# A change to a kernel

A Trainium2 kernel in raw Bass. Each change is traced through the code before it is run; then its result is given, and at the end why.

## The inputs

From the reference program:

~~~python
kernel_name = 'mk_gnn_ffn_d2_gnn_r8_1ed52c'
~~~

The reference program's inputs, by name, type and shape:

~~~text
x: float32 [6250, 256]
src: int32 [106250]
dst: int32 [106250]
edge_weight: float32 [106250]
L0_gnn_W6: float32 [256, 256]
L0_gnn_b6: float32 [256]
L0_gnn_W7: float32 [256, 256]
L0_gnn_b7: float32 [256]
L0_gnn_Wp: float32 [256, 256]
L0_gnn_bp: float32 [256]
L0_ffn_Wr: float32 [256, 8]
L0_ffn_br: float32 [8]
L0_ffn_W1: float32 [8, 256, 512]
L0_ffn_b1: float32 [8, 512]
L0_ffn_W2: float32 [8, 512, 256]
L0_ffn_b2: float32 [8, 256]
L0_ffn_gamma: float32 [256]
L0_ffn_beta: float32 [256]
L1_gnn_W1: float32 [256, 256]
L1_gnn_b1: float32 [256]
L1_gnn_W2: float32 [256, 256]
L1_gnn_b2: float32 [256]
L1_ffn_gate_w: float32 [256, 8]
L1_ffn_gate_b: float32 [8]
L1_ffn_w1: float32 [8, 256, 1024]
L1_ffn_b1: float32 [8, 1024]
L1_ffn_w2: float32 [8, 1024, 256]
L1_ffn_b2: float32 [8, 256]
~~~

## The kernel

This version passes the check below. Parts that the changes do not touch are left out, as marked.

~~~python
import concourse.bass as bass
from concourse import mybir
from contextlib import ExitStack
N = 6250
D = 256
NE = 106250
P = 128
NT = -(-N // P)
NP = NT * P
LAST = N - (NT - 1) * P
U = 7
VR = 4
RL = 4 * U
GROUPS = ((0, 2), (2, 4), (4, 5), (5, 6), (6, 7))
NI = NT // U
KC = D // P
ROW1 = D + 4
Q = 4
RS_ = 8
PX = (NT - 1) * D // (Q * ROW1)
ROUND = RS_ + PX
PXT = -(-PX * Q * ROW1 // D)
NB = -(-NE // (P * P))
NC = -(-(-(-NE // P)) // 16) * 16
NGR = NC // Q
AHEAD = 4
BEHIND = 5
W = 64
LOW = 64
HIGH = NP // LOW
NPW = NP + W
# ... lines 32 to 36 left out
NG = -(-NE // (P * P)) * P // Q
BK = 4
# ... lines 39 to 44 left out
LASTR = CAP - (RB - 1) * P
HALF = (CAP + 1) // 2
DUMP = E1 * CAP
CLEAR = -(-DUMP // (16 * P))
# ... lines 49 to 54 stand in the diff
    def __init__(self, sem, base=0):
        self.sem, self.base, self.k, self.i, self.per = sem, base, 0, None, 0
    def tell(self, ins, n=1):
# ... lines 58 to 60 left out
    def now(self, back=0):
        v = self.base + self.k - back
# ... lines 63 to 71 left out
def gnn_ffn(nc, x, src, dst, edge_weight, W6, b6, W7, b7, Wp, bp, Wr, br, W1a, b1a, W2a, b2a, gamma, beta,
            G1, g1, G2, g2, gate_w, gate_b, w1, b1, w2, b2, out):
    f32, i32, u32, i16, bf16 = (mybir.dt.float32, mybir.dt.int32, mybir.dt.uint32, mybir.dt.int16, mybir.dt.bfloat16)
    ALU, ACT, AX, ENG = mybir.AluOpType, mybir.ActivationFunctionType, mybir.AxisListType, mybir.EngineType
    def ts(t, w):
        return bass.ds(t * w, w)
# ... lines 78 to 80 left out
    tab2 = nc.dram_tensor("tab2", [NP, D], f32).ap()
# ... lines 82 to 89 left out
    with ctx:
        def sb(name, shape, dt=f32):
            return ctx.enter_context(nc.sbuf_tensor(name, shape, dt))
        def sem(name):
            return ctx.enter_context(nc.semaphore(name))
        X = sb("X", [P, NT * D])
        ACC = sb("ACC", [P, (NT + 1) * D])
        WORK = sb("WORK", [P, 14912])
# ... lines 98 to 101 left out
        XIN = sb("XIN", [P, U * D])
        XT = sb("XT", [P, U * D])
        WA = sb("WA", [P, KC * D])
        WBC = sb("WBC", [P, 2 * KC * D])
        BA = sb("BA", [P, D])
        BB = sb("BB", [P, D])
        BC = sb("BC", [P, D])
        GAM = sb("GAM", [P, D])
        BET = sb("BET", [P, D])
        IDN = sb("IDN", [P, P])
# ... lines 112 to 118 stand in the diff
        IOTA = sb("IOTA", [P, P], i16)
        VALID = sb("VALID", [P, NT])
        MV = sb("MV", [P, NT * 2])
        RS = sb("RS", [P, NT])
        SD = sb("SD", [P, NT])
        DINV = sb("DINV", [P, NT])
# ... lines 125 to 144 left out
        ZERO = sb("ZERO", [P, 1])
# ... lines 146 to 157 left out
        PSA = ctx.enter_context(nc.psum_tensor("PSA", [P, 8 * 512], f32))
        PS = [PSA[:, b * 512:(b + 1) * 512] for b in range(8)]
# ... lines 160 to 188 left out
        SEL = [v[:, k * Q * P:(k + 1) * Q * P] for v, n in ((XIN, 3), (XT, 2)) for k in range(n)]
# ... lines 190 to 197 left out
        EXF = XIN[0:1, 2 * NG:3 * NG + 1]
        SPT = XIN[0:1, 2 * EC - NG:2 * EC].bitcast(i32)
        INT, PART = XIN[:, 0:EC].bitcast(i32), XT[:, 0:EC]
        TT = WORK[:, 0:2 * U * D]
        TU = WORK[:, 2 * U * D:3 * U * D]
        H7T = [WORK[:, 5376 + k * KC * GT:5376 + (k + 1) * KC * GT] for k in range(2)]
        HID = [XIN, XT]
        RUN, RSM = [XIN[:, k * D:(k + 1) * D] for k in range(2)], XIN[:, 2 * D:2 * D + NT]
# ... lines 206 to 211 stand in the diff
        XT0 = WORK[:, 4096:4096 + KC * GT]
        H0 = WORK[:, 5888:5888 + 2 * FC0 * GT]
        B2P = ACC[:, 0:2 * D]
        H1 = WORK[:, 0:FC1 * CAP]
        XT1 = WORK[:, 7824:7824 + KC * CAP]
        YS = WORK[:, 9780:9780 + 2 * RB * D]
        W1L = ACC[:, 0:2 * KC * F1]
        W2L = ACC[:, 4096:4096 + 2 * FC1 * D]
# ... lines 220 to 239 left out
        s_pad, s_const = sem("pads_set"), sem("constants_ready")
        s_x, s_e, s_w, s_par = sem("x_loaded"), sem("edges_loaded"), sem("weights_loaded"), sem("parameters_loaded")
# ... lines 242 to 247 left out
        s_deg, s_cnt, s_root = sem("degrees_ready"), sem("counts_ready"), sem("count_roots_ready")
# ... lines 249 to 252 left out
        s_dost, s_accz, s_zf = sem("degree_column_stored"), sem("sums_cleared"), sem("slots_cleared")
# ... lines 254 to 257 left out
        s_mm, s_od, s_stg = sem("product_ready"), sem("product_taken"), sem("tile_stored")
        s_st = [sem(f"stores_of_batch_{k}") for k in range(2)]
        s_put = sem("tile_staged")
        s_free, s_tick = sem("groups_summed"), sem("ticks")
        s_row = [sem(f"rows_gathered_{q}") for q in range(RS_)]
        s_rx = [sem(f"first_rows_gathered_{q}") for q in range(PX)]
        s_sel, s_mx = sem("selection_ready"), sem("selection_more")
        s_p, s_pe = sem("sums_ready"), sem("sums_more")
        s_vx, s_sums = sem("further_window_steps"), sem("layer_summed")
        s_ri, s_rr = sem("wide_group_indices"), sem("wide_group_rows")
        s_rp, s_rs = sem("wide_group_products"), sem("wide_group_roots")
# ... lines 269 to 275 stand in the diff
        s_nrv = sem("length_scales_ready")
        s_tt, s_ft = sem("sums_transposed"), sem("transposed_sums_copied")
        s_mean, s_rl, s_e1, s_x1 = sem("mean_ready"), sem("route_logits"), sem("exp_input"), sem("exp_done")
# ... lines 279 to 300 left out
        TAB1, TAB2, TAB3, TAB4 = range(4)
# ... lines 302 to 315 left out
        def wait_rows(engine, layer, g):
            if in_x(layer, g):
                engine.wait_ge(s_rx[slot_of(layer, g)], 16 * Q * (g // ROUND + 1))
            else:
                engine.wait_ge(s_row[slot_of(layer, g)], 16 * Q * (turn_of(layer, g) // RS_ + 1))
# ... lines 321 to 324 left out
        def by_block(v):
            return v.rearrange("p (c n) -> p c n", c=KC)
        def window_count(engine, g):
            return nc.values_load_multi_w_load_instructions(
                EXTRA[0:1, bass.ds(g, 1)], engines=(engine,), min_val=0, max_val=NP // W,
                skip_runtime_bounds_check_because="a count of windows of nodes")[1][0]
        def stage(t):
            s = t % (2 * U)
            return TT[:, s * D:(s + 1) * D]
        def sums(t):
# ... lines 335 to 340 stand in the diff
            return PS[t % BK][:, 0:D]
        def slot_6(t):
            return PS[t % 3][:, 0:DG]
        def slot_n(n):
            return PS[4 + n % 2][:, 0:D]
        def slot_g(n):
            return PS[6][:, n * EM:(n + 1) * EM]
        def gate_of(j):
            return PS[3]
        def counts_of(v, j):
            first, end = GROUPS[j]
# ... lines 352 to 372 left out
        def _(sp):
# ... lines 374 to 382 left out
            def store_table(k, tab):
                for i in range(NI):
                    b = i % 2
                    for u in range(U):
                        t = U * i + u
# ... lines 388 to 397 stand in the diff
            sp.dma_start(WA[:, :].rearrange("p (k d) -> p k d", k=KC),
                         W6.rearrange("(k p) d -> p k d", p=P)).then_inc(s_w, 16)
            for sb_t, dr in ((BA, b6), (BC, bp), (GAM, gamma), (BET, beta)):
                sp.dma_start(sb_t[:, :], dr.rearrange("(a d) -> a d", a=1).to_broadcast([P, D])).then_inc(s_par, 16)
            sp.dma_start(GBS[:, :], gate_b.rearrange("(a d) -> a d", a=1).to_broadcast([P, E1])).then_inc(s_par, 16)
            sp.dma_start(WRS[:, :].rearrange("p (k e) -> p k e", k=KC),
                         Wr.rearrange("(k p) e -> p k e", p=P)).then_inc(s_par, 16)
            sp.dma_start(GWS[:, :].rearrange("p (k e) -> p k e", k=KC)[:, :, 0:E1],
                         gate_w.rearrange("(k p) e -> p k e", p=P)).then_inc(s_par, 16)
            sp.dma_start(SM[0:1, 8:8 + E0], br.rearrange("(a e) -> a e", a=1)).then_inc(s_par, 16)
            with nc.allow_non_contiguous_dma(reason="256 elements, once"):
                sp.dma_start(B7C[:, :], b7.rearrange("(c p) -> p c", p=P)).then_inc(s_par, 16)
            store_table(TAB1, tab1)
            sp.wait_ge(s_deg, 1)
            sp.dma_start(tab1_v[:, :, D:ROW1], DOX[:, :].rearrange("p (h c) -> p h c", c=4)).then_inc(s_dost, 16)
            sp.wait_ge(s_const, 14)
            for k in range(CLEAR):
                sp.dma_start(slots_x[k * 16 * P:(k + 1) * 16 * P, :].rearrange("(t p) d -> p t d", p=P),
                             FILL[:, :].rearrange("p (a d) -> p a d", a=1).to_broadcast([P, 16, ROW1])).then_inc(s_zf, 16)
# ... lines 417 to 420 left out
            sp.wait_ge(s_din, 1)
            sp.dma_start(degrees_d, DEGROW[:, 0:NP]).then_inc(s_cst, 16)
            sp.wait_ge(s_cst, 16)
# ... lines 424 to 437 stand in the diff
                skip_runtime_bounds_check_because="an argmax over the experts")
            for k, e in enumerate(chosen):
                sp.dma_start(W1S[:, k * KC * F0:(k + 1) * KC * F0].rearrange("p (k f) -> p k f", k=KC),
# ... lines 441 to 444 left out
            for k, e in enumerate(chosen):
                sp.dma_start(W2S[:, k * FC0 * D:(k + 1) * FC0 * D].rearrange("p (k f) -> p k f", k=FC0),
                             W2a[bass.ds(e, 1), :, :].rearrange("e (k p) f -> p (e k) f", p=P)).then_inc(s_fl, 16)
                sp.dma_start(B2P[:, k * D:(k + 1) * D], b2a[bass.ds(e, 1), :].to_broadcast([P, D])).then_inc(s_fl, 16)
# ... lines 449 to 451 left out
            for sb_t, dr in ((BA, g1), (BB, g2)):
                sp.dma_start(sb_t[:, :], dr.rearrange("(a d) -> a d", a=1).to_broadcast([P, D])).then_inc(s_w2, 16)
            store_table(TAB3, tab3)
            store_table(TAB4, tab4)
            def load_expert(e):
# ... lines 457 to 461 left out
                sp.dma_start(B2L[k][:, :], b2[e:e + 1, :].to_broadcast([P, D])).then_inc(s_lw[k], 16)
# ... lines 463 to 470 left out
            sp.wait_ge(s_tt, 4 * NT)
# ... lines 472 to 486 left out
        def _(po):
            for tile, value in ((IDN, 0.0), (ONE, 1.0), (EPSL, EPS_LN), (EPSD, EPS_DEG), (ZERO, 0.0), (VALID, 1.0)):
                po.memset(tile[:, :], value).then_inc(s_const, 1)
            po.memset(FILL[:, 0:D], 0.0).then_inc(s_const, 1)
            po.memset(FILL[:, D:ROW1], float(N)).then_inc(s_const, 1)
            po.memset(DIB_END, 0.0).then_inc(s_const, 1)
            po.memset(GWS[:, :].rearrange("p (k e) -> p k e", k=KC)[:, :, E1:EM], -1.0 / D).then_inc(s_const, 1)
            po.iota(IOTA[:, :], pattern=[[1, P]], base=0, channel_multiplier=0).then_inc(s_const, 1)
            po.wait_ge(s_const, 11)
            po.affine_select(out=IDN[:, :], in_=IDN[:, :], compare_op=ALU.not_equal, fill=1.0, base=0,
                             pattern=[[-1, P]], channel_multiplier=1).then_inc(s_const, 1)
            po.affine_select(out=TRI[:, :], in_=FILL[:, 0:P], compare_op=ALU.is_ge, fill=-1.0, base=0,
# ... lines 499 to 504 stand in the diff
                    if layer == 0 and g == ROUND:
                        po.wait_ge(s_din, 1)
                        po.memset(SDG, 0.0).then_inc(s_sz, 1)
                    if in_x(layer, g):
                        if g >= ROUND:
                            po.wait_ge(s_free, 4 + g - ROUND + 1)
                    elif m >= RS_:
                        po.wait_ge(s_free, 4 + group_of_turn(m - RS_) + 1)
                    if layer == 0 and 2 <= g < ROUND:
                        po.wait_ge(s_dp, RS_ * (g - 1))
# ... lines 515 to 521 left out
            def hold(semaphore, value):
                po.wait_ge(semaphore, value)
                po.sem_inc(s_tick, 1)
            turn = po.alloc_register("wide_turn")
            po.reg_mov(turn, 1)
            def gather_wide(tab, width):
                with po.If(window_count(ENG.Pool, NG) > 0):
                    with po.Fori(0, NGR) as g:
                        with po.If(window_count(ENG.Pool, g) > 0):
                            hold(s_ri, po.snap(turn))
                            for k in range(Q):
                                po.indirect_dma_start(
                                    out=ROWS[k][:, 0:width], out_offset=None, in_=tab[:, :],
                                    in_offset=bass.IndirectOffsetOnAxis(ap=IDX[:, k:k + 1].bitcast(u32), axis=0))\
                                    .then_inc(s_rr, 16)
                            po.reg_add(turn, turn, 1)
                        po.nop()
# ... lines 539 to 549 stand in the diff
            po.wait_ge(s_es, 1)
            for b in range(NBT):
                if b >= 2:
                    po.wait_ge(s_hp, b - 1)
# ... lines 554 to 557 left out
                last.then_inc(s_hg, 1)
            table_stored(TAB1)
            po.wait_ge(s_dost, 16)
# ... lines 561 to 568 stand in the diff
            gather_edges(2, tab3, D)
            gather_wide(tab3, D)
            table_stored(TAB4)
            po.iota(NIDI.bitcast(i32), pattern=[[P, NT]], base=0, channel_multiplier=1).then_inc(s_nid, 1)
            po.iota(E8I.bitcast(i32), pattern=[[0, NT], [1, E1]], base=0, channel_multiplier=0).then_inc(s_nid, 1)
# ... lines 574 to 608 left out
        def _(pe):
            pe.wait_ge(s_const, 14)
# ... lines 611 to 635 left out
            for g in range(NGR):
                k, n = divmod(g, RS_)
                if not n and k >= 4:
                    pe.wait_ge(s_da, RS_ * (k - 3))
# ... lines 640 to 643 left out
                if n == RS_ - 1:
                    last.then_inc(s_dp, RS_)
            pe.wait_ge(s_span, 1)
            wide = pe.alloc_register("wide_degrees")
            pe.reg_mov(wide, 1)
            with pe.If(window_count(ENG.PE, NG) > 0):
                with pe.Fori(0, NGR) as g:
                    extra = window_count(ENG.PE, g)
                    with pe.If(extra > 0):
                        with pe.Fori(0, extra):
                            pe.wait_ge(s_dmx, pe.snap(wide))
                            degree_sums(PS[1][0:2, 0:W], EWX, SDG).then_inc(s_dpe, 1)
# ... lines 656 to 659 left out
            more, turn = pe.alloc_register("more_windows"), pe.alloc_register("wide_rows")
# ... lines 661 to 677 left out
            def gate_node(n):
                if n < NT + KC:
                    pe.wait_ge(s_lc, n + 1)
                for c in range(KC):
                    last = pe.matmul(slot_g(n), XG[n % 2][:, c * P:(c + 1) * P] if n < NT + KC else ONE[:, :],
                                     GWS[:, c * EM:(c + 1) * EM], start=(c == 0), stop=(c == KC - 1))
                last.then_inc(s_gate, 1)
            def gate_step(g):
                n, turn = divmod(g, 3)
                if turn == 1 and n < NT + KC:
# ... lines 688 to 693 stand in the diff
                    if layer == 0:
                        pe.wait_ge(s_scl, g + 1)
                    else:
                        pe.wait_ge(s_sel, NGR * (layer - 1) + g + 1)
# ... lines 698 to 704 stand in the diff
                            pe.wait_ge(s_rr, pe.snap(turn))
                            pe.nop()
                            pe.reg_add(turn, turn, 16 * Q)
                            with pe.Fori(0, extra):
                                pe.wait_ge(s_mx, pe.snap(more))
# ... lines 710 to 715 stand in the diff
                if t >= turned(n):
                    pe.wait_ge(s_ft, NT * n + t - turned(n) + 1)
                for c in range(KC):
                    last = pe.transpose(slot_f(t, n)[:, c * P:(c + 1) * P], sums(t)[:, c * P:(c + 1) * P], IDN[:, :])
                last.then_inc(s_tt, 1)
            def tile_products(w, used, taken, n):
                for t in range(BK - 1):
                    turn_sums(t, n)
                for t in range(NT):
                    if t + BK - 1 < NT:
                        turn_sums(t + BK - 1, n)
                    pe.wait_ge(s_ft, NT * n + t + 1)
                    if t >= BK:
                        pe.wait_ge(taken, t - BK + 1)
                    for c in range(KC):
                        last = pe.matmul(slot_p(t), FT[t % BK][:, c * P:(c + 1) * P], w[:, c * D:(c + 1) * D],
# ... lines 732 to 740 stand in the diff
                for n in range(4 * i, 4 * i + 4):
                    hf, fo = n // 2 % 2, n % 2
                    if n >= 3:
                        pe.wait_ge(s_h7, n - 2)
                    for c in range(KC):
                        last = pe.matmul(PS[n % 3][:, 0:GT // 2], WB[:, c * D + fo * P:c * D + (fo + 1) * P],
# ... lines 747 to 776 left out
            pe.wait_ge(s_par, 144)
# ... lines 778 to 823 left out
            pe.matmul(PS[7][:, 0:2], ONE[0:1, :], SM[0:1, 120:122], start=True, stop=True).then_inc(s_wabp, 1)
# ... lines 825 to 847 left out
            for t in range(NT):
                if t + BK - 1 < NT:
                    turn_sums(t + BK - 1, 3)
                pe.wait_ge(s_ft, NT * 3 + t + 1)
# ... lines 852 to 908 left out
        def _(ac):
# ... lines 910 to 913 left out
            ac.dma_start(X[:, 0:full * D].rearrange("p (t d) -> p t d", d=D),
                         x[0:full * P, :].rearrange("(t p) d -> p t d", p=P)).then_inc(s_x, 16)
            ac.dma_start(X[0:LAST, full * D:NT * D], x[full * P:N, :]).then_inc(s_x, 16)
            ac.wait_ge(s_const, 14)
# ... lines 918 to 922 left out
            def normalise_first(t):
                if t >= 2 * U and t % U == 0:
                    ac.wait_ge(s_stg, t - U)
                ac.activation(stage(t), X[:, t * D:(t + 1) * D], ACT.Identity, bias=NMR[:, t:t + 1],
                              scale=RS[:, t:t + 1]).then_inc(s_put, 1)
# ... lines 928 to 953 left out
            def scale_selection(g):
                ac.wait_ge(s_nm, g + 1)
                for j in range(Q):
                    part = SEL[g % NS][:, j * P:(j + 1) * P]
                    last = ac.activation(part, part, ACT.Copy, scale=NRM[:, Q * g + j:Q * g + j + 1])
                last.then_inc(s_scl, 1)
# ... lines 960 to 965 stand in the diff
                scale_selection(g)
            for g in range(NGR):
                if g + 3 < NGR:
# ... lines 969 to 974 stand in the diff
                with ac.Fori(0, NGR) as g:
                    with ac.If(window_count(ENG.Activation, g) > 0):
                        ac.wait_ge(s_rp, ac.snap(turn))
                        ac.activation(DRT[:, 0:Q], PRD[:, 0:Q], ACT.Sqrt, bias=EPSD[:, :]).then_inc(s_rs, 1)
# ... lines 979 to 999 stand in the diff
                    ac.wait_ge(s_u3, 4 * (i - 1))
                for u in range(U):
                    copy_turned(by_block(SFT[i % 2])[:, :, u * P:(u + 1) * P], U * i + u, 1)
            for i in range(2):
                copy_batch(i)
            for n in range(4 * NI):
# ... lines 1006 to 1009 left out
                ac.activation(H7T[i % 2][:, fo * GT + hf * (GT // 2):fo * GT + (hf + 1) * (GT // 2)],
                              PS[n % 3][:, 0:GT // 2], ACT.Relu, bias=B7C[:, fo:fo + 1]).then_inc(s_h7, 1)
# ... lines 1012 to 1029 left out
            def gelus(i):
                for q in range(NU):
                    fe, hf = q // 2, q % 2
                    ac.wait_ge(s_up, NU * i + q + 1)
                    ac.activation(H0[:, fe * GT + hf * (GT // 2):fe * GT + (hf + 1) * (GT // 2)],
                                  PS[q % 4][:, 0:GT // 2], ACT.Gelu, bias=B1S[:, fe:fe + 1]).then_inc(s_hid, 1)
# ... lines 1036 to 1063 left out
            def stage_scaled(t):
# ... lines 1065 to 1067 left out
                ac.activation(sums(t), HID[i % 2][:, u * D:(u + 1) * D], ACT.Copy, scale=NRV[:, t:t + 1])\
                    .then_inc(s_put, 1)
# ... lines 1070 to 1102 left out
            for n in range(NT + KC):
# ... lines 1104 to 1106 left out
                ac.activation(XG[n % 2], slot_n(n), ACT.Copy).then_inc(s_lc, 1)
            ac.wait_ge(s_gate, NT + KC + 1)
            ac.activation(LG, PS[6][:, 0:NT * EM], ACT.Copy).then_inc(s_lc, 1)
            for c in range(KC):
                ac.activation(WG[:, c * DG + D:(c + 1) * DG], slot_g(NT + c), ACT.Copy).then_inc(s_lc, 1)
            ac.activation(GSUM[:, :], slot_g(NT + KC), ACT.Copy).then_inc(s_lc, 1)
# ... lines 1113 to 1149 left out
        def _(ve):
            def settle():
                ve.wait_ge(s_dv, dve.now())
            def hold(semaphore, value):
                ve.wait_ge(semaphore, value)
                ve.sem_inc(s_tick, 1)
# ... lines 1156 to 1174 left out
            ve.sem_inc(s_free, 4)
# ... lines 1176 to 1181 left out
            ve.tensor_reduce(TEMP[:, NB:2 * NB], df3, AX.X, ALU.max).then_inc(s_meta, 1)
# ... lines 1183 to 1200 left out
            ve.wait_ge(s_const, 14)
# ... lines 1202 to 1224 left out
            for b in range(NBT):
# ... lines 1226 to 1231 left out
                if b == FIRST:
                    ve.wait_ge(s_x, 32)
# ... lines 1234 to 1245 left out
            ve.tensor_copy(DOX[:, :].rearrange("p (h c) -> p h c", c=4)[:, :, 0:1],
                           PS[0][0:LOW, 0:HIGH].rearrange("p (h a) -> p h a", a=1)).then_inc(s_deg, 1)
            ve.wait_ge(s_metal, 16)
            step(ve.tensor_reduce(GMIN, META[:, 0:EC].rearrange("p (g k) -> p g k", k=Q), AX.X, ALU.min))
            step(ve.tensor_reduce(GMAX, META[:, EC:2 * EC].rearrange("p (g k) -> p g k", k=Q), AX.X, ALU.max))
            settle()
            step(ve.tensor_copy(BASE[:, :], GMIN[0:1, :]))
            step(ve.tensor_tensor(EXF[:, 0:NG], GMAX[0:1, :], GMIN[0:1, :], ALU.subtract))
            settle()
            step(ve.tensor_reduce(EXF[:, NG:NG + 1], EXF[:, 0:NG], AX.X, ALU.max))
            dst_4 = DST[:, :].rearrange("p (g k) -> p g k", k=Q)
# ... lines 1257 to 1265 stand in the diff
                ve.reg_mov(r, value)
                return r
            z, zd, zx, zr, zw = (register(name, value) for name, value in (
                ("more_windows", 1), ("more_degrees", 1), ("window_steps", 0), ("wide_turn", 1), ("wide_rows", 16 * Q)))
            zx_next = ve.alloc_register("next_upper_tile")
            zu, zl = ve.alloc_register("upper_tile"), ve.alloc_register("lower_tile")
# ... lines 1272 to 1329 left out
            def chained(ins):
                ins.then_inc(s_vx, 1)
                ve.reg_add(zx, zx, 1)
# ... lines 1333 to 1340 stand in the diff
                            base = a_node(first_node(g))
                            chained(ve.tensor_copy(IDX[:, :], edges(SRC, g)))
                            ve.sem_inc(s_ri, 1)
                            if not layer:
                                wide_norms(g, base, extra)
                            chained(ve.tensor_copy(DRX[:, :], edges(DST, g)))
                            up, low = nc.values_load_multi_w_load_instructions(
                                SPOT[0:1, bass.ds(2 * g, 2)], engines=(ENG.DVE,), min_val=0, max_val=NT * D,
# ... lines 1349 to 1351 left out
                            with ve.Fori(0, extra) as e:
                                chained(ve.tensor_scalar(DRX[:, :], DRX[:, :], float(P), None, ALU.subtract))
                                chained(place(SELX, DRX[:, :]))
                                if layer < 2:
                                    chained(weight_places(SELX, g))
                                ve.sem_inc(s_mx, 1)
                                hold(s_pe, ve.snap(z))
                                ve.reg_add(z, z, 1)
                                ve.reg_add(zu, zu, D)
                                chained(add_half(0, True, a_tile(ve.snap(zl))))
                                chained(add_half(0, False, a_tile(ve.snap(zu))))
                                ve.reg_mov(zx_next, zl)
# ... lines 1364 to 1369 stand in the diff
                d = DIE[:, 0:Q]
                chained(select(SELD, edges(REL, g)))
                chained(degrees_of(DEGS, SELD, base))
                chained(sum_of(d, DEGS))
                chained(ve.tensor_copy(DRX[:, :], edges(REL, g)))
                with ve.Fori(0, extra) as e:
                    chained(ve.tensor_scalar(DRX[:, :], DRX[:, :], float(W), None, ALU.subtract))
                    chained(select(SELD, DRX[:, :]))
# ... lines 1378 to 1383 left out
                ve.sem_inc(s_rp, 1)
# ... lines 1385 to 1398 left out
            def sum_weighted():
# ... lines 1400 to 1417 left out
                for g in range(NGR):
# ... lines 1419 to 1431 left out
                    if n < NGR:
                        step(degrees_of(DEGS, SELD, window_of(n)))
                        step(place(SEL[n % NS], edges(DST, n)))
# ... lines 1435 to 1437 left out
                    step(add_sums(g % 4, spot))
                    settle()
                    if n < NGR:
# ... lines 1441 to 1447 stand in the diff
                        for j in range(Q):
                            c = Q * g + j
                            last = ve.tensor_scalar(SEL[g % NS][:, j * P:(j + 1) * P], PLACES, DST[:, c:c + 1],
                                                    NRM[:, c:c + 1], ALU.is_equal, ALU.mult)
                        last.then_inc(s_sel, 1)
                    else:
                        place(SEL[g % NS], edges(DST, g)).then_inc(s_sel, 1)
                number_places()
                for g in range(AHEAD):
                    load_spots(g)
# ... lines 1458 to 1463 stand in the diff
                        load_spots(g + AHEAD)
                        choose(g + AHEAD)
                    between(g)
                    ve.wait_ge(s_free, 4 + NGR * layer + g + 1)
                wide_groups(layer)
# ... lines 1469 to 1476 left out
            def wide_degrees():
                with ve.If(window_count(ENG.DVE, NG) > 0):
                    with ve.Fori(0, NGR) as g:
                        extra = window_count(ENG.DVE, g)
                        with ve.If(extra > 0):
                            base = a_node(first_node(g))
                            chained(ve.tensor_copy(EWX[:, :], EWO[:, bass.ds(2 * Q * g, 2 * Q)]))
                            chained(ve.tensor_copy(DRX[:, :], edges(REL, g)))
                            with ve.Fori(0, extra) as e:
                                chained(ve.tensor_scalar(DRX[:, :], DRX[:, :], float(W), None, ALU.subtract))
                                chained(select(SDG[:, 0:Q * W], DRX[:, :]))
                                ve.sem_inc(s_dmx, 1)
# ... lines 1489 to 1493 left out
            ve.wait_ge(s_accz, 1)
            for b in range(RS_):
                degree_selection(b).then_inc(s_sd, 1)
            for g in range(NGR):
                k, n = divmod(g, RS_)
                load_window(g)
                if not n:
                    ve.wait_ge(s_dp, g + RS_)
                if g:
                    ve.wait_ge(s_da, g)
                add_degrees(PS[1 + k % 4][0:2, n * W:(n + 1) * W], window_of(g)).then_inc(s_da, 1)
                if n % 2 and g // 2 + RS_ < NGR // 2:
                    degree_selection(g // 2 + RS_).then_inc(s_sd, 1)
            ve.wait_ge(s_da, NGR)
            wide_degrees()
            ve.sem_inc(s_din, 1)
# ... lines 1510 to 1523 left out
            step(ve.tensor_scalar(both[:, :, 1:2], SPT.rearrange("p (g a) -> p g a", a=1), float(D), None, ALU.mult))
# ... lines 1525 to 1527 left out
            step(ve.scalar_tensor_tensor(DST[:, :], PART, float(P), DST[:, :], ALU.mult, ALU.add))
            settle()
            ve.wait_ge(s_dibd, 16)
            sum_weighted()
# ... lines 1532 to 1549 stand in the diff
            def scales_of_rows(i):
                ve.wait_ge(s_sb, NI + i + 1)
                step(ve.reciprocal(RS[:, U * i:U * (i + 1)], SD[:, U * i:U * (i + 1)]))
                settle()
# ... lines 1554 to 1600 left out
            ve.tensor_reduce(NEG, RSM, AX.X, ALU.add).then_inc(s_run, 1)
            ve.wait_ge(s_tot, 1)
            ve.tensor_scalar(MNT[:, :], PS[5][:, 0:KC], 1.0 / N, None, ALU.mult).then_inc(s_mean, 1)
# ... lines 1604 to 1644 left out
            def feed(i):
                for u in range(U):
                    t = U * i + u
                    ve.tensor_scalar(slot(HID[i % 2], u), X[:, t * D:(t + 1) * D], MV[:, 2 * t:2 * t + 1],
                                     RS[:, t:t + 1], ALU.subtract, ALU.mult).then_inc(s_xin, 1)
            feed(0)
            ve.tensor_tensor(row(112), row(111), row(110), ALU.subtract).then_inc(s_e1, 1)
# ... lines 1652 to 1709 left out
            def stage_third(i):
# ... lines 1711 to 1716 left out
                for t in range(U * i, U * (i + 1)):
                    ve.tensor_scalar(sums(t), X[:, t * D:(t + 1) * D], MV[:, 2 * t:2 * t + 1], RSD[:, t:t + 1],
                                     ALU.subtract, ALU.mult).then_inc(s_put, 1)
# ... lines 1720 to 1738 left out
            def begin_node(t):
                if t < NT:
                    x_t = X[:, t * D:(t + 1) * D]
                    ve.scalar_tensor_tensor(x_t, x_t, OPR[:, t:t + 1], BB[:, :], ALU.mult, ALU.add).then_inc(s_xn, 1)
            ve.wait_ge(s_put, NT * (TAB3 + 1))
            sum_edges(2, begin_node)
            def copy_turned(t):
                ve.wait_ge(s_tt, 2 * NT + t + 1)
                if t >= BK:
                    ve.wait_ge(s_u5, t - BK + 1)
                ve.tensor_copy(FT[t % BK], slot_f(t, 2)).then_inc(s_ft, 1)
            def hidden(t):
                i, u = t // U, t % U
                if i >= 2:
                    ve.wait_ge(s_put, NT * TAB4 + t - 2 * U + 1)
# ... lines 1754 to 1756 left out
            def length_scales(i):
# ... lines 1758 to 1763 left out
                ve.tensor_tensor(nr, nr, DINV[:, U * i:U * (i + 1)], ALU.mult).then_inc(s_nrv, 1)
# ... lines 1765 to 1773 left out
            ve.wait_ge(s_put, NT * (TAB4 + 1))
# ... lines 1775 to 1800 left out
            def choose(j):
# ... lines 1802 to 1815 left out
                ve.tensor_tensor(ta, lg, spread(MX, t0, t1), ALU.subtract).then_inc(s_ei, 1)
# ... lines 1817 to 1912 left out
            for e in range(E1):
                k = e % 2
                tokens_of(e)
                for r in range(RB):
# ... lines 1917 to 1920 left out
                    ve.tensor_tensor(y, PS[BK + r % BK][0:rows, 0:D], B2L[k][0:rows, :], ALU.add).then_inc(s_1y, 1)
# ... lines 1922 to 1934 left out
                    ve.tensor_tensor(y, XIN[0:rows, n % U * D:(n % U + 1) * D], c, ALU.add).then_inc(s_sum, 1)
# ... lines 1936 to 1954 left out
~~~

## The check

Each version is built for the chip and then run in the instruction-level simulator with its race detector on. The run must end, and the outputs must be finite and agree with the reference within bounds. A version can fail by a data race, a semaphore race, a deadlock, NaN or inf, wrong values, a read of memory that it has not written, or a refusal by the build. The simulator fills memory that was never written with NaN and refuses most reads of bytes that still belong to an earlier tile.

## Change 1, to the kernel above

~~~diff
--- before.py
+++ after.py
@@ -49,6 +49,11 @@
 GT = U * P
 EM = E1 + 1
 DG = D + EM
+DONE = [max(0, ((g - 7) * 242) >> 10) for g in range(NGR)]
+READY = [min([g for g in range(NGR) if DONE[g] > t], default=NGR) for t in range(NT)]
+TAIL = min(t for t in range(NT) if READY[t] + AHEAD >= NGR)
+EARLY = {READY[t] + AHEAD: t for t in range(TAIL)}
+assert len(EARLY) == TAIL and NT - TAIL == 3 and READY[TAIL - 1] + AHEAD + 2 == NGR
 EPS_LN = 1e-5
 EPS_DEG = 1e-12
 class Count:
@@ -112,7 +117,7 @@
         ONE = sb("ONE", [P, P])
         TRI = sb("TRI", [P, P])
         BASE = sb("BASE", [1, NG], i32)
-        EXTRA = sb("EXTRA", [1, NG + 1], i32)
+        EXTRA = sb("EXTRA", [1, NG + 2], i32)
         EWX = sb("EWX", [P, 2 * Q])
         SPOT = sb("SPOT", [1, 2 * NG], i32)
         IDX = sb("IDX", [P, Q], i32)
@@ -206,6 +211,12 @@
         RSL, NEG = XIN[:, 3 * D:3 * D + 1], XIN[:, 3 * D + 1:3 * D + 2]
         SFT = [WORK[:, 8960 + k * KC * GT:8960 + (k + 1) * KC * GT] for k in range(2)]
         FT = [WORK[:, 8960 + k * D:8960 + (k + 1) * D] for k in range(BK)]
+        FT0 = [XT[:, 2 * Q * P + k * D:2 * Q * P + (k + 1) * D] for k in range(2)]
+        STAGED = [XIN[:, 3 * Q * P:3 * Q * P + D], BB[:, :], SEL[4][:, 0:D]]
+        REDO, REDO_T, REDO_Y = FT0[0], FT0[1], STAGED[0]
+        BOUND = WORK[0:1, RS_ * Q * ROW1 + NPW:RS_ * Q * ROW1 + NPW + NGR]
+        LATE = WORK[0:1, RS_ * Q * ROW1 + NPW + NGR:RS_ * Q * ROW1 + NPW + NGR + 2]
+        assert RS_ * Q * ROW1 + NPW + NGR + 2 <= 14912
         XG = [WORK[:, RS_ * Q * ROW1 + k * D:RS_ * Q * ROW1 + (k + 1) * D] for k in range(2)]
         W1S = WORK[:, 0:2 * KC * F0]
         W2S = WORK[:, 2048:2048 + 2 * FC0 * D]
@@ -269,7 +280,7 @@
         s_span = sem("windows_ready")
         s_prd, s_dr = sem("degree_products_ready"), sem("degree_roots_ready")
         s_nm, s_scl = sem("norms_ready"), sem("selection_scaled")
-        s_u2, s_a2 = sem("second_product"), sem("second_product_biased")
+        s_u2, s_rd = sem("second_product"), sem("rows_redone")
         s_u3, s_h7, s_d3, s_a3 = sem("third_up"), sem("third_hidden"), sem("third_product"), sem("third_added")
         s_xn, s_xb = sem("node_sums_begun"), sem("node_sums_biased")
         s_u5, s_a5, s_u6, s_a6 = sem("fifth_product"), sem("fifth_taken"), sem("sixth_product"), sem("sixth_added")
@@ -335,6 +346,14 @@
             return ACC[:, t * D:(t + 1) * D]
         def turned(n):
             return 2 if n == 1 else BK
+        def early_f(t):
+            return PS[4 if t <= TAIL else t - TAIL - 1][:, 0:D]
+        def early_p(t):
+            return PS[5 if t <= TAIL else t - TAIL + 1][:, 0:D]
+        def staged(t):
+            return STAGED[t % 2 if t < TAIL + 2 else 2]
+        def stores_before(k, b):
+            return 16 * sum(((NT + 1 - b) // 2 if j == TAB2 else U * (4, 3)[b]) for j in range(k))
         def slot_f(t, n):
             return PS[8 - turned(n) + t % turned(n)][:, 0:D]
         def slot_p(t):
@@ -388,10 +407,36 @@
                         sp.wait_ge(s_put, NT * k + t + 1)
                         sp.dma_start(tab[t * P:(t + 1) * P, 0:D], sums(t) if k >= TAB3 else stage(t)).then_inc(s_st[b], 16)
                     if i:
-                        sp.wait_ge(s_st[1 - b], 16 * U * ((4, 3)[1 - b] * k + (i - 1) // 2 + 1))
+                        sp.wait_ge(s_st[1 - b], stores_before(k, 1 - b) + 16 * U * ((i - 1) // 2 + 1))
                         sp.sem_inc(s_stg, U)
-                sp.wait_ge(s_st[0], 16 * U * 4 * (k + 1))
+                sp.wait_ge(s_st[0], stores_before(k, 0) + 16 * U * 4)
                 sp.sem_inc(s_stg, U)
+            def tile_landed(k, t):
+                sp.wait_ge(s_st[t % 2], stores_before(k, t % 2) + 16 * (t // 2 + 1))
+                sp.sem_inc(s_stg, 1)
+            def store_tiles(k, tab):
+                for t in range(NT):
+                    if 2 <= t <= TAIL:
+                        tile_landed(k, t - 2)
+                    if t == TAIL:
+                        tile_landed(k, t - 1)
+                    sp.wait_ge(s_put, NT * k + t + 1)
+                    sp.dma_start(tab[t * P:(t + 1) * P, 0:D], staged(t)).then_inc(s_st[t % 2], 16)
+                    if k == TAB2 and READY[t] <= 2 * ROUND < READY[min(t + 1, NT - 1)]:
+                        load_rows_again()
+                for b in range(2):
+                    sp.wait_ge(s_st[b], stores_before(k + 1, b))
+                sp.sem_inc(s_stg, NT - TAIL)
+            redone = sp.alloc_register("redone_rows")
+            sp.reg_mov(redone, 1)
+            def store_redone(tab):
+                with sp.If(window_count(ENG.SP, NG + 1) > 0):
+                    with sp.Fori(0, NT) as t:
+                        sp.wait_ge(s_rd, sp.snap(redone))
+                        sp.sem_inc(s_tick, 1)
+                        sp.dma_start(tab[ts(t, P), 0:D], REDO_Y).then_inc(s_rs, 16)
+                        sp.reg_add(redone, redone, 1)
+                    sp.nop()
             sp.wait_ge(s_metad, 32)
             sp.dma_start(META.rearrange("p (r c) -> p r c", r=2),
                          meta_d.rearrange("(a r) c -> a r c", a=1).to_broadcast([P, 2, EC])).then_inc(s_metal, 16)
@@ -424,14 +469,16 @@
             sp.dma_start(DIB[:, 0:NP], degrees_d[0:1, :].to_broadcast([P, NP])).then_inc(s_dibd, 16)
             with nc.allow_non_contiguous_dma(reason="6272 elements, once"):
                 sp.dma_start(CNT[:, :], degrees_d[1:2, :].rearrange("a (t p) -> p (a t)", p=P)).then_inc(s_cld, 16)
-            sp.wait_ge(s_free, 4 + 2 * ROUND)
-            sp.dma_start(X[:, 0:PXT * D].rearrange("p (t d) -> p t d", d=D),
-                         x[0:PXT * P, :].rearrange("(t p) d -> p t d", p=P)).then_inc(s_x, 16)
+            def load_rows_again():
+                sp.wait_ge(s_free, 4 + 2 * ROUND)
+                sp.dma_start(X[:, 0:PXT * D].rearrange("p (t d) -> p t d", d=D),
+                             x[0:PXT * P, :].rearrange("(t p) d -> p t d", p=P)).then_inc(s_x, 16)
+            store_tiles(TAB2, tab2)
+            store_redone(tab2)
             sp.wait_ge(s_sums, 1)
             for sb_t, dr in ((WB, W7), (WC, Wp)):
                 sp.dma_start(sb_t.rearrange("p (k d) -> p k d", k=KC),
                              dr.rearrange("(k p) d -> p k d", p=P)).then_inc(s_w, 16)
-            store_table(TAB2, tab2)
             sp.wait_ge(s_ex, 1)
             _, chosen = nc.values_load_multi_w_load_instructions(
                 EXI[0:1, 0:2], engines=(ENG.SP,), min_val=0, max_val=E0 - 1,
@@ -499,6 +546,7 @@
                              pattern=[[1, P]], channel_multiplier=-1).then_inc(s_const, 1)
             po.affine_select(out=VALID[:, NT - 1:NT], in_=VALID[:, NT - 1:NT], compare_op=ALU.is_ge, fill=0.0,
                              base=LAST - 1, pattern=[[0, 1]], channel_multiplier=-1).then_inc(s_const, 1)
+            po.iota(BOUND.bitcast(i32), pattern=[[242, NGR]], base=-7 * 242, channel_multiplier=0).then_inc(s_const, 1)
             def gather_edges(layer, tab, width):
                 for g in range(NGR):
                     m = turn_of(layer, g)
@@ -539,11 +587,6 @@
                     po.nop()
             def table_stored(k):
                 po.wait_ge(s_stg, NT * (k + 1))
-            def clear_behind(products):
-                for i in range(NI):
-                    po.wait_ge(products, U * (i + 1))
-                    end = U * (i + 1) if i < NI - 1 else NT + 1
-                    po.memset(ACC[:, U * i * D:end * D], 0.0).then_inc(s_accz, 1)
             po.memset(EWO[:, :], 1.0).then_inc(s_ewo, 1)
             po.memset(DEGROW, 0.0).then_inc(s_accz, 1)
             po.wait_ge(s_slo, 1)
@@ -561,8 +604,8 @@
             po.wait_ge(s_span, 1)
             gather_edges(0, tab1, ROW1)
             gather_wide(tab1, ROW1)
-            clear_behind(s_tt)
             table_stored(TAB2)
+            po.wait_ge(s_sums, 1)
             gather_edges(1, tab2, D)
             gather_wide(tab2, D)
             table_stored(TAB3)
@@ -688,6 +731,34 @@
                     turn_node(n)
                 if turn == 2 and 2 <= n < NT + KC + 3:
                     gate_node(n - 2)
+            def early_turn(t):
+                pe.wait_ge(s_free, 4 + READY[t])
+                if 0 < t <= TAIL:
+                    pe.wait_ge(s_ft, t)
+                for c in range(KC):
+                    last = pe.transpose(early_f(t)[:, c * P:(c + 1) * P], sums(t)[:, c * P:(c + 1) * P], IDN[:, :])
+                last.then_inc(s_tt, 1)
+            def second_product(into, turned_rows):
+                pe.matmul(into, ONE[0:1, :], BA[0:1, :], start=True, stop=False)
+                for c in range(KC):
+                    last = pe.matmul(into, turned_rows[:, c * P:(c + 1) * P], WA[:, c * D:(c + 1) * D],
+                                     start=False, stop=(c == KC - 1))
+                return last
+            def early_product(t):
+                pe.wait_ge(s_ft, t + 1)
+                if 0 < t <= TAIL:
+                    pe.wait_ge(s_put, NT * TAB2 + t)
+                second_product(early_p(t), FT0[t % 2]).then_inc(s_u2, 1)
+            def redo_second():
+                with pe.Fori(0, NT):
+                    pe.wait_ge(s_mx, pe.snap(more))
+                    for c in range(KC):
+                        last = pe.transpose(PS[0][:, c * P:(c + 1) * P], REDO[:, c * P:(c + 1) * P], IDN[:, :])
+                    last.then_inc(s_pe, 1)
+                    pe.reg_add(more, more, 1)
+                    pe.wait_ge(s_mx, pe.snap(more))
+                    second_product(PS[1][:, 0:D], REDO_T).then_inc(s_pe, 1)
+                    pe.reg_add(more, more, 1)
             def sum_edges(layer):
                 for g in range(NGR):
                     wait_rows(pe, layer, g)
@@ -698,7 +769,16 @@
                     product(SEL[g % NS], rows_of(layer, g), g % 4).then_inc(s_p, 1)
                     if layer == 3:
                         gate_step(g)
-                with pe.If(window_count(ENG.PE, NG) > 0):
+                    if layer == 0 and g in EARLY:
+                        early_turn(EARLY[g])
+                    if layer == 0 and g - 1 in EARLY:
+                        early_product(EARLY[g - 1])
+                if layer == 0:
+                    for t in range(TAIL, NT):
+                        early_turn(t)
+                    for t in range(TAIL, NT):
+                        early_product(t)
+                with pe.If(window_count(ENG.PE, NG + (layer == 0)) > 0):
                     with pe.Fori(0, NGR) as g:
                         extra = window_count(ENG.PE, g)
                         with pe.If(extra > 0):
@@ -710,6 +790,8 @@
                                 product(SELX, ROWS[0:Q], 0).then_inc(s_pe, 1)
                                 pe.reg_add(more, more, 1)
                         pe.nop()
+                    if layer == 0:
+                        redo_second()
                     pe.nop()
                 pe.wait_ge(s_sums, layer + 1)
             def turn_sums(t, n):
@@ -732,9 +814,9 @@
                                          start=(c == 0), stop=(c == KC - 1))
                     last.then_inc(used, 1)
             pe.wait_ge(s_span, 1)
+            pe.wait_ge(s_par, 144)
             sum_edges(0)
-            tile_products(WA, s_u2, s_a2, 0)
-            pe.wait_ge(s_a2, NT)
+            pe.wait_ge(s_put, NT * (TAB2 + 1))
             sum_edges(1)
             def third_up(i):
                 pe.wait_ge(s_ft, NT + U * (i + 1))
@@ -960,6 +1042,16 @@
             def copy_turned(into, t, n):
                 ac.wait_ge(s_tt, NT * n + t + 1)
                 ac.activation(into, by_block(slot_f(t, n)), ACT.Copy).then_inc(s_ft, 1)
+            def copy_early(t):
+                ac.wait_ge(s_tt, t + 1)
+                if t >= 2:
+                    ac.wait_ge(s_u2, t - 1)
+                ac.activation(FT0[t % 2], early_f(t), ACT.Copy).then_inc(s_ft, 1)
+            def rectify(t):
+                ac.wait_ge(s_u2, t + 1)
+                if 2 <= t < TAIL + 2:
+                    ac.wait_ge(s_stg, NT * TAB2 + t - 1)
+                ac.activation(staged(t), early_p(t), ACT.Relu).then_inc(s_put, 1)
             for g in range(3):
                 roots(g)
             for g in range(2):
@@ -969,6 +1061,15 @@
                     roots(g + 3)
                 if g + 2 < NGR:
                     scale_selection(g + 2)
+                if g in EARLY:
+                    copy_early(EARLY[g])
+                if g - 2 in EARLY:
+                    rectify(EARLY[g - 2])
+            rectify(TAIL - 1)
+            for t in range(TAIL, NT):
+                copy_early(t)
+            for t in range(TAIL, NT):
+                rectify(t)
             turn = ac.alloc_register("wide_turn")
             ac.reg_mov(turn, 1)
             with ac.If(window_count(ENG.Activation, NG) > 0):
@@ -979,21 +1080,12 @@
                         ac.reg_add(turn, turn, 1)
                     ac.nop()
                 ac.nop()
+            ac.wait_ge(s_sums, 1)
+            for first, end in ((0, U), (U, NT + 1)):
+                ac.activation(ACC[:, first * D:end * D], ZERO[:, :].to_broadcast([P, (end - first) * D]), ACT.Copy)\
+                    .then_inc(s_accz, 1)
             ac.wait_ge(s_cnt, 1)
             ac.activation(DINV[:, :], CNT[:, :], ACT.Sqrt).then_inc(s_root, 1)
-            for m in range(NT + BK - 1):
-                if m < NT:
-                    if m >= BK:
-                        ac.wait_ge(s_u2, m - BK + 1)
-                    copy_turned(by_block(FT[m % BK]), m, 0)
-                t = m - BK + 1
-                if t < 0:
-                    continue
-                i = t // U
-                ac.wait_ge(s_a2, t + 1)
-                if i >= 2:
-                    ac.wait_ge(s_stg, NT * TAB2 + U * (i - 1))
-                ac.activation(stage(t), TU[:, t % U * D:(t % U + 1) * D], ACT.Relu).then_inc(s_put, 1)
             ac.wait_ge(s_par, 144)
             def copy_batch(i):
                 if i >= 2:
@@ -1257,9 +1349,10 @@
             step(ve.tensor_tensor(REL.rearrange("p (g k) -> p g k", k=Q), dst_4,
                                   GMIN.rearrange("p (g a) -> p g a", a=1).to_broadcast([P, NG, Q]), ALU.subtract))
             settle()
-            step(ve.tensor_copy(EXTRA[:, :], EXF))
-            settle()
-            ve.tensor_scalar(EXTRA[:, :], EXTRA[:, :], 6, None, ALU.arith_shift_right).then_inc(s_span, 1)
+            extra = EXTRA[:, 0:NG + 1]
+            step(ve.tensor_copy(extra, EXF))
+            settle()
+            ve.tensor_scalar(extra, extra, 6, None, ALU.arith_shift_right).then_inc(s_span, 1)
             ve.wait_ge(s_span, 1)
             def register(name, value):
                 r = ve.alloc_register(name)
@@ -1333,8 +1426,26 @@
                 hold(s_vx, ve.snap(zx))
             def window_of(g):
                 return firsts[g // RS_][g % RS_]
+            def redo_second():
+                with ve.Fori(0, NT) as t:
+                    chained(ve.tensor_copy(REDO, ACC[:, ts(t, D)]))
+                    ve.sem_inc(s_mx, 1)
+                    hold(s_pe, ve.snap(z))
+                    ve.reg_add(z, z, 1)
+                    chained(ve.tensor_copy(REDO_T, PS[0][:, 0:D]))
+                    ve.sem_inc(s_mx, 1)
+                    hold(s_pe, ve.snap(z))
+                    ve.reg_add(z, z, 1)
+                    chained(ve.tensor_scalar(REDO_Y, PS[1][:, 0:D], 0.0, None, ALU.max))
+                    ve.sem_inc(s_rd, 1)
+                    ve.reg_add(zr, zr, 15)
+                    hold(s_rs, ve.snap(zr))
+                    ve.reg_add(zr, zr, 1)
             def wide_groups(layer):
-                with ve.If(window_count(ENG.DVE, NG) > 0):
+                with ve.If(window_count(ENG.DVE, NG + (layer == 0)) > 0):
+                    if layer == 0:
+                        ve.wait_ge(s_put, NT * (TAB2 + 1))
+                        ve.wait_ge(s_stg, NT * (TAB2 + 1))
                     with ve.Fori(0, NGR) as g:
                         extra = window_count(ENG.DVE, g)
                         with ve.If(extra > 0):
@@ -1364,6 +1475,8 @@
                                 ve.reg_mov(zl, zu)
                                 ve.reg_mov(zu, zx_next)
                         ve.nop()
+                    if layer == 0:
+                        redo_second()
                     ve.nop()
                 ve.sem_inc(s_sums, 1)
             def wide_norms(g, base, extra):
@@ -1441,7 +1554,27 @@
                         step(sum_of(quad(DIE, n), DEGS))
                     ve.sem_inc(s_free, 1)
                     settle()
+                    if g == RS_:
+                        look_for_late_groups()
                 wide_groups(0)
+            def look_for_late_groups():
+                ve.wait_ge(s_const, 15)
+                bound = BOUND.bitcast(i32)
+                step(ve.tensor_scalar(bound, bound, 10, None, ALU.arith_shift_right))
+                step(ve.tensor_copy(LATE[:, 1:2], EXTRA[:, NG:NG + 1]))
+                settle()
+                step(ve.tensor_scalar(BOUND, bound, float(P), None, ALU.mult))
+                settle()
+                step(ve.tensor_tensor(BOUND, BOUND, BASE[:, 0:NGR], ALU.subtract))
+                settle()
+                step(ve.tensor_reduce(LATE[:, 0:1], BOUND, AX.X, ALU.max))
+                settle()
+                step(ve.tensor_scalar(LATE[:, 0:1], LATE[:, 0:1], 0.0, None, ALU.is_gt))
+                settle()
+                step(ve.tensor_tensor(LATE[:, 0:1], LATE[:, 0:1], LATE[:, 1:2], ALU.max))
+                settle()
+                step(ve.tensor_copy(EXTRA[:, NG + 1:NG + 2], LATE[:, 0:1]))
+                settle()
             def sum_edges(layer, between):
                 def choose(g):
                     if layer == 1:
@@ -1458,6 +1591,8 @@
                     choose(g)
                 for g in range(NGR):
                     spot = spots_of(g)
+                    if layer == 1 and not g:
+                        ve.wait_ge(s_accz, 3)
                     ve.wait_ge(s_p, NGR * layer + g + 1)
                     add_sums(g % 4, spot).then_inc(s_free, 1)
                     if g + AHEAD < NGR:
@@ -1532,18 +1667,13 @@
             ve.wait_ge(s_par, 144)
             ve.wait_ge(s_cld, 16)
             ve.tensor_scalar(CNT[:, :], CNT[:, :], 1.0, 1e-12, ALU.add, ALU.max).then_inc(s_cnt, 1)
-            ve.wait_ge(s_root, 1)
-            step(ve.reciprocal(DINV[:, :], DINV[:, :]))
-            for t in range(NT):
-                ve.wait_ge(s_u2, t + 1)
-                if t >= U:
-                    ve.wait_ge(s_put, NT * TAB2 + t - U + 1)
-                ve.tensor_tensor(TU[:, t % U * D:(t % U + 1) * D], slot_p(t), BA[:, :], ALU.add).then_inc(s_a2, 1)
             def add_bias(t):
                 if t < NT:
                     x_t = X[:, t * D:(t + 1) * D]
                     step(ve.tensor_tensor(x_t, x_t, BC[:, :], ALU.add))
-            ve.wait_ge(s_accz, 1 + NI)
+                if t == NT:
+                    ve.wait_ge(s_root, 1)
+                    step(ve.reciprocal(DINV[:, :], DINV[:, :]))
             ve.wait_ge(s_x, 48)
             sum_edges(1, add_bias)
             summed = []
~~~

### Trace

1. The diff in order.
   - Constants: DONE, READY, TAIL, EARLY, with asserts.
   - EXTRA grows by one word.
   - New views: FT0 (XT), STAGED (XIN tail, BB, SEL[4]), REDO*, and BOUND/LATE (end of WORK).
   - s_a2 goes and s_rd comes.
   - Helpers early_f/early_p take banks 4, 5 and 0 to 3. `stores_before` recounts s_st.
   - SP: `store_tiles(TAB2)`, `load_rows_again`, `store_redone`.
   - Pool: one iota on s_const; `clear_behind` is replaced by a wait on s_sums.
   - PE: early turns and products inside layer 0, plus a redo loop and an s_par wait.
   - ACT: `copy_early`, `rectify`, and the ACC clear on s_accz.
   - DVE: late test, redo, s_accz ≥ 3 at layer 1, reciprocal of DINV moved into `add_bias`.

2. Constants. NT=49, NC=832, NGR=208, NG=224, ROUND=19. READY[t] = 7+ceil(4.2314(t+1)): READY[0]=12, READY[45]=202, READY[46]=206, READY[47]=READY[48]=208. 202+4=206 < 208 and 206+4=210, so TAIL=46, NT-TAIL=3, and 202+4+2=208. All asserts hold. EARLY has 46 distinct keys, since the spacing is 4 or 5.

3. Can a tile be turned before its last sum? `early_turn(t)` waits `4 + READY[t]`, meaning groups 0..READY[t]-1. A later group g starts at tile DONE[g] > t or above unless it is late. About 17 edges per node give a start tile near 0.235g, against 0.236g-1.65 in the bound. A margin over a tile remains, and exceptions are caught by `BOUND*P - BASE > 0`. With t=0: groups 0..11 are summed, and DONE[12]=1. Closed by that wait and the redo branch.

4. Late test operands. iota writes BOUND as int32, (g-7)*242; DVE shifts by 10, multiplies by 128 into fp32, subtracts BASE, and takes max and is_gt. A `settle()` stands between dependent operations. EXTRA[225] is written at g=8 and settled before later s_free increments. PE reads it after s_free ≥ 212; SP reads it after s_put 98, which depends on that; DVE reads its own write. No reader precedes the write.

5. Does the fifteenth s_const increment upset `wait_ge(s_const, 14)`? The first fourteen come from Pool and the iota is issued after them. Each Q7 core takes instructions in order and completion needs all cores, per the Trainium skill's GPSIMD Engine Reference, so fourteen still means the first fourteen.

6. Banks. For t ≤ 46 turns use bank 4 and products bank 5; layer products use 0..3. Turn t waits s_ft ≥ t, so the copy of t-1 has left bank 4. Product t waits s_put ≥ 49+t, so the ReLU of t-1 has left bank 5. For t=47, 48: turns use banks 0, 1 and products 2, 3, after s_free ≥ 212, when DVE has taken every group. Layer 1 products start after s_put 98, the last ReLU. No two engines meet in a bank.

7. FT0. Copy t waits s_u2 ≥ t-1, so product t-2, the last reader of FT0[t%2], is finished. t=2 waits 1; t=48 waits 47. The slots are right.

8. ACT and PE at a middle trip, t=6: READY=37, key 41. PE at g=41 does product 41, then waits s_free 41 and s_ft 6. ACT at g=41 copies 6; PE at g=42 makes product 6; ACT at g=43 rectifies, needing s_stg 49+5, tile 4 landed. SP reaches that at its t=6, before waiting on s_put. DVE never waits for early work in the ordinary path, so no cycle forms.

9. Tail. ACT: rectify(45), copies 46..48, rectify 46..48. PE: turns 46..48, products 46..48. Copy 48 needs s_u2 47, product 46, which needs s_ft 47 and s_put 95; both precede on ACT. rectify(47) needs s_stg 95; SP at t=46 lands 44 and 45 before its s_put wait. The final increment of 3 brings 95 to 98, which Pool awaits. This runs through.

10. SP detail. `load_rows_again` fires where READY[t] ≤ 38 < READY[t+1]: READY[6]=37, READY[7]=41, so t=6 only. It waits s_free 42; tile 6 is stored after group 41's product, so the wait is already near and depends on nothing behind it. The s_x total of 48 is kept.

11. Store counts. TAB1 gives 28 and 21 stores; TAB2 gives 25 and 24. For a later table `stores_before` has 16*53 and 16*45. tile t+2 is issued only after tile t landed, up to 46; 46 and 48 share s_st[0], but only their total is awaited. Full counts mean landed data.

12. STAGED aliases. XIN 1536:1792 held SPT, whose last DVE read precedes the first group's sums. BB gets g2 only after SP's store waits. SEL[4] is used at t=48; its last layer 0 group is 204, and PE has finished it. Layer 1 writes SEL[4] in `choose(4)`, after s_p of group 0, whose rows need s_stg 98. Closed. The lines placing SELX and SELD are left out; the wide branch waits s_put and s_stg 98 before its writes.

13. BOUND occupies WORK 14656:14864 and LATE ends at 14866, within 14912. DIB seems to end at 14656, though the lines defining the neighbours are left out; nothing printed overlaps them while BOUND lives.

14. ACC clear. ACT has waited s_u2 49 (all transposes done) and s_sums 1 (all sums settled). It adds two to s_accz, making 3; DVE waits 3 before the first layer 1 add. DVE's earlier wait for 1 precedes both. The removed 1+NI wait is covered.

15. Removed waits. s_cnt then s_root: ACT computes the root after its clear, and DVE waits s_root at t=49 of layer 1, after setting s_cnt before that layer. BA is now read by PE after s_par 144, the full nine loads. WA's wait on s_w is not in the printed lines; the old code read WA at nearly the same place.

16. Bias matmul: ONE[0:1,:] and BA[0:1,:] give K=1, start True, then two accumulations in one 256-column output of one bank. The first clears the bits as the PSUM page requires; the turns are in another bank. Legal.

17. Redo counts: zr goes 1→16, then 17→32, matching SP's 16 per store on s_rs. PE and DVE alternate on s_mx and s_pe. Balanced even when taken.

18. Weighing: no step found a fault. The riskiest access is the ReLU into a staging slot still read by a store, closed by `ac.wait_ge(s_stg, NT * TAB2 + t - 1)`. The remaining doubt is the unseen neighbours of BOUND and FT0. The forecast is a pass.

Verdict before the run: it passes the check (chance of passing: 73 in 100).

### Result

The version passed the check. It also gave the right result on a Trainium2 chip.

## Why change 1 passed

A near version failed with a semaphore race:

~~~text
SemaphoreRace: SP (I-400) waits for semaphore $146 stores_of_batch_0 >= 832, which can be met by SP (I-394) (incremented it to 832) and also by SP (I-398) (incremented it to 848): on hardware the wait may pass after either.
~~~

From that version to this one:

~~~diff
--- before.py
+++ after.py
@@ -425,6 +425,7 @@
                     if k == TAB2 and READY[t] <= 2 * ROUND < READY[min(t + 1, NT - 1)]:
                         load_rows_again()
-                for t in range(TAIL, NT):
-                    tile_landed(k, t)
+                for b in range(2):
+                    sp.wait_ge(s_st[b], stores_before(k + 1, b))
+                sp.sem_inc(s_stg, NT - TAIL)
             redone = sp.alloc_register("redone_rows")
             sp.reg_mov(redone, 1)
~~~

The easiest place to break is the end of `store_tiles`. With TAIL = 46, `if 2 <= t <= TAIL:` gives tile 48 no wait for tile 46, so both stores may be in flight on `s_st[0]`.

TAB1 left 16·28 = 448 there. Tile 46, the 24th store of its parity, brings 832, and tile 48 brings 848. The near version ended with `tile_landed(k, t)` for 46, 47 and 48, so it waited for 832 after both stores had been issued. The message names that wait, met by I-394 (to 832) and by I-398 (to 848); these are likely the stores of tiles 46 and 48.

This version waits only for `stores_before(k + 1, b)`: 448 + 16·25 = 848 and 336 + 16·24 = 720, totals that need every store. Then `sp.sem_inc(s_stg, NT - TAIL)` adds 3, taking 95 to 98, which `table_stored(TAB2)` awaits. In the earlier trips tile t-2 is awaited before tile t is issued, so only one store per semaphore is in flight.

The rule comes from the message. The DMA page agrees: engine completions of a later DMA can fill an earlier count. In the near version the final 848 still guarded `s_stg` 98 and no printed wait needs 96 or 97, so wrong data on a chip looks unlikely; not run.

The trace in hindsight. The forecast was right. Step 11 decided it: "46 and 48 share s_st[0], but only their total is awaited". Its totals 16·53 = 848 and 16·45 = 720 recount correctly. Step 18 ranked the staging slot reuse as riskiest, while the near version broke at the shared count.

Step 8's "DVE never waits for early work" is too wide: it holds only for direct waits. PE issues `early_turn(6)`, with its `s_ft` wait, before group 42's product, so later products, and the sums that need them, stand behind it. No cycle follows: the turn needs `s_free` 41, whose sums come from products issued before it, and the copy of tile 5, which ACT issues before the scaling that group 41's product awaits.

Steps 12, 13 and 15 leaned on left-out lines: SELX and SELD, the end of DIB, and the wait for WA. The pass supports them for the paths run. Whether the redo branch ran is not shown. Step 15 is also wrong that the old code read WA "at nearly the same place": the old code read it after `sum_edges(0)`, while this version first reads it after group 17's product, inside that layer.

To carry over. When a change rewrites how DMA stores are counted, list for each wait which stores may be in flight on that semaphore. Where two may be, and nothing orders the later one's increments after the earlier one's, wait only for the total that needs both.
